# A change to a kernel

A Trainium2 kernel in Tile for eight cores. Each change is traced through the code before it is run; then its result is given, and at the end why.

## The inputs

From the reference program:

~~~python
kernel_name = 'mk_seq_postln_d1_jaxref_r8_38d937'
~~~

The reference program's inputs, by name, type and shape, before any split over the cores:

~~~text
L0_attn_u: bfloat16 [4, 1024, 128]
L0_attn_W_in: bfloat16 [256, 128]
L0_attn_log_lambda: bfloat16 [256]
L0_attn_W_out: bfloat16 [128, 256]
L0_attn_D: bfloat16 [128]
L0_ffn_ln1_w: bfloat16 [128]
L0_ffn_ln2_w: bfloat16 [128]
L0_ffn_Wq: bfloat16 [128, 128]
L0_ffn_bq: bfloat16 [128]
L0_ffn_Wk: bfloat16 [128, 32]
L0_ffn_bk: bfloat16 [32]
L0_ffn_Wv: bfloat16 [128, 32]
L0_ffn_bv: bfloat16 [32]
L0_ffn_qn_w: bfloat16 [8]
L0_ffn_kn_w: bfloat16 [8]
L0_ffn_Wg: bfloat16 [8, 8]
L0_ffn_bg: bfloat16 [8]
L0_ffn_Wo: bfloat16 [128, 128]
L0_ffn_bo: bfloat16 [128]
L0_ffn_Wr: bfloat16 [128, 8]
L0_ffn_br: bfloat16 [8]
L0_ffn_W1: bfloat16 [8, 128, 512]
L0_ffn_b1: bfloat16 [8, 512]
L0_ffn_W2: bfloat16 [8, 256, 128]
L0_ffn_b2: bfloat16 [8, 128]
~~~

## The kernel

This version passes the check below.

~~~python
import numpy as np
import ml_dtypes
import concourse.bass as bass
from concourse import mybir
BF = mybir.dt.bfloat16
F32 = mybir.dt.float32
I32 = mybir.dt.int32
ACTF = mybir.ActivationFunctionType
ALU = mybir.AluOpType
P = 128
NEG = -1.0e30
def input_shard_spec():
    return {"L0_attn_u": (("core_a", "core_b"), None, None)}
def _tables():
    inv_freq = 1.0 / 10000.0 ** (np.arange(0, 8, 2, dtype=np.float64) / 8.0)
    rope = np.zeros((2, P, 4, 2, 3, 8), np.float32)
    p = np.arange(P)
    for par in range(2):
        for c in range(4):
            toks = [128 * (2 * c + p // 64) + 64 * par + p % 64]
            for b in range(2):
                half = np.where(p < 64, par, 1 - par)
                toks.append(128 * (2 * c + b) + 64 * half + p % 64)
            for h in range(3):
                f = toks[h][:, None] * inv_freq[None, :]
                rope[par, :, c, 0, h, :] = np.concatenate([np.cos(f), np.cos(f)], 1)
                rope[par, :, c, 1, h, :] = np.concatenate([-np.sin(f), np.sin(f)], 1)
    kmask = np.zeros((2, P, 1), np.float32)
    kmask[0, 64:] = 1.0
    bdmask = (p[:, None] // 8 == p[None, :] // 8).astype(np.float32)
    rep = (np.arange(8)[:, None] == p[None, :] % 8).astype(np.float32)
    return rope, kmask, bdmask, rep
def kernel(tc, ins, outs):
    nc = tc.nc
    bf = ml_dtypes.bfloat16
    rope_np, kmask_np, bd_np, rep_np = _tables()
    rk_np = np.concatenate([rope_np.reshape(2, P, 192), kmask_np], 2)
    rope_d = nc.inline_tensor(rk_np.astype(bf), "rope_c")
    bd_d = nc.inline_tensor(bd_np.astype(bf), "bd_c")
    rep_d = nc.inline_tensor(rep_np.astype(bf), "rep_c")
    u, W_in, ll, W_out, D = (ins["L0_attn_" + n] for n in ("u", "W_in", "log_lambda", "W_out", "D"))
    (ln1_w, ln2_w, Wq, bq, Wk, bk, Wv, bv, qn_w, kn_w, Wg, bg, Wo, bo, Wr, br, W1, b1, W2, b2) = (
        ins["L0_ffn_" + n]
        for n in "ln1_w ln2_w Wq bq Wk bk Wv bv qn_w kn_w Wg bg Wo bo Wr br W1 b1 W2 b2".split()
    )
    out = outs[0]
    V, S, G, T = nc.vector, nc.scalar, nc.gpsimd, nc.tensor
    def col(ap):
        return ap[:].unsqueeze(1)
    def row(ap, n=P):
        return ap[:].partition_broadcast(n)
    with (
        tc.sbuf_pool(name="const", bufs=1) as cp,
        tc.sbuf_pool(name="work", bufs=2) as wp,
        tc.sbuf_pool(name="pt", bufs=4) as pp,
        tc.psum_pool(name="ps_s", bufs=2) as ps_s,
        tc.psum_pool(name="ps_a", bufs=1) as ps_a,
        tc.psum_pool(name="ps_m", bufs=3) as ps_m,
    ):
        def mm(o, l, r, start=True, stop=True, **k):
            return T.matmul(o, l, r, start=start, stop=stop, skip_group_check=True, **k)
        def psm(shape, dt=F32):
            return ps_m.tile(shape, dt, name="psm", tag="psm")
        def ct(shape, dt, name):
            return cp.tile(shape, dt, name=name)
        u_nat = ct([P, 8, P], BF, "u_nat")
        uv = u[0].rearrange("(b p) d -> p b d", p=P)
        win_nat = ct([P, 2, P], BF, "win_nat")
        wout_nat = ct([P, P, 2], BF, "wout_nat")
        llt = ct([P, 2], BF, "llt")
        Dt = ct([P, 1], BF, "Dt")
        l1 = ct([P, 2], BF, "l1")
        wqkv_n = ct([P, 192], BF, "wqkv_n")
        bqkv = ct([P, 192], BF, "bqkv")
        wqk = ct([P, 2, 8], BF, "wqk")
        rk = ct([P, 193], BF, "rk")
        sm8 = ct([8, 12], BF, "sm8")
        eyeb = ct([P, P], BF, "eyeb")
        eye = ct([P, P], F32, "eye")
        onec = ct([P, 1], BF, "onec")
        epsc = ct([P, 3], F32, "epsc")
        qpd = ct([P, 4, 4, 128], BF, "qpd")
        kpd = ct([P, 8, 128], BF, "kpd")
        vaug = ct([P, 8, 4, 9], BF, "vaug")
        lam = ct([P, 2], F32, "lam")
        oml = ct([P, 2], F32, "oml")
        el = ct([P, 2], F32, "el")
        winT = ct([P, 256], BF, "winT")
        uT = ct([P, 4, 2, 2, 64], BF, "uT")
        xs = [ct([P, 4, 2, 2, 64], BF, f"xs{h}") for h in range(2)]
        KT = ct([P, 8, 4, P], BF, "KT")
        Q4 = ct([P, 4, 4, P], BF, "Q4")
        x1b = ct([P, 4, P], F32, "x1b")
        x1s = ct([P, 4, P], F32, "x1s")
        rope = ct([P, 4, 2, 24, 8], BF, "rope")
        w8 = ct([P, 8], F32, "w8")
        woc = ct([P, 2, P], BF, "woc")
        wot = ct([P, 2, P], F32, "wot")
        wom = ct([P, 2], F32, "wom")
        Df = ct([P, 2], F32, "Df")
        dc = ct([P, P], BF, "dc")
        l1f = ct([P, 2], F32, "l1f")
        wqkv = ct([P, 192], BF, "wqkv")
        rep = ct([8, P], BF, "rep")
        bdm = ct([P, P], BF, "bdm")
        bo_b = ct([P, P], BF, "bo_b")
        wo_n = ct([P, P], BF, "wo_n")
        wr_n = ct([P, 8], BF, "wr_n")
        br_b = ct([P, 8], BF, "br_b")
        w1 = ct([P, 8, 512], BF, "w1")
        w2 = ct([P, 8, 2, P], BF, "w2")
        b1p = ct([16, 512], BF, "b1p")
        b2p = ct([16, P], BF, "b2p")
        one1 = ct([P, 1], F32, "one1")
        wgr = ct([8, 16, 8], BF, "wgr")
        wgbd = ct([P, P], BF, "wgbd")
        bgn = ct([P, 1], F32, "bgn")
        wrf = ct([P, 8], F32, "wrf")
        gather = [ct([P, 8, P], BF, f"gather{c}") for c in range(4)]
        mine = [ct([P, P], BF, f"mine{c}") for c in range(4)]
        rkv = rk[:, 0:192].rearrange("p (c t h d) -> p c t h d", c=4, t=2, h=3)
        kpv = kpd[:].rearrange("p b (g r) -> p b g r", g=4)
        qpv = qpd[:].rearrange("p c j (g r) -> p c (j g) r", g=4)
        spar = nc.gpsimd.partition_id() % 2
        tpar = nc.tensor.partition_id() % 2
        tpar = nc.tensor.snap(tpar)
        toth = nc.tensor.snap(1 - tpar)
        def half(t, c, sel):
            return t[:, c, :, bass.ds(sel, 1), :]
        def loads():
            D_ = nc.sync.dma_start
            D_(out=u_nat[:, 0:2, :], in_=uv[:, 0:2, :])
            nc.scalar.dma_start(out=llt[:], in_=ll[:].rearrange("(p h) -> p h", h=2))
            nc.scalar.dma_start(out=win_nat[:], in_=W_in[:, :].rearrange("(p h) d -> p h d", h=2))
            S.preload_act_table_set("natural_log_exp_and_others")
            D_(out=wout_nat[:], in_=W_out[:, :].rearrange("d (p h) -> d p h", h=2))
            nc.gpsimd.dma_start(out=Dt[:], in_=col(D))
            nc.gpsimd.dma_start(out=l1[:, 0:1], in_=col(ln1_w))
            nc.gpsimd.dma_start(
                out=rk[:], in_=rope_d[bass.ds(spar, 1), :, :].rearrange("o p a -> (o p) a"),
            )
            nc.gpsimd.dma_start(out=wqk[:, 0, :], in_=row(qn_w))
            nc.gpsimd.dma_start(out=wqk[:, 1, :], in_=row(kn_w))
            D_(out=u_nat[:, 2:4, :], in_=uv[:, 2:4, :])
            D_(out=wqkv_n[:, 0:128], in_=Wq[:, :])
            D_(out=wqkv_n[:, 128:160], in_=Wk[:, :])
            D_(out=wqkv_n[:, 160:192], in_=Wv[:, :])
            D_(out=u_nat[:, 4:6, :], in_=uv[:, 4:6, :])
            D_(out=bqkv[:, 0:128], in_=row(bq))
            D_(out=bqkv[:, 128:160], in_=row(bk))
            D_(out=bqkv[:, 160:192], in_=row(bv))
            D_(out=u_nat[:, 6:8, :], in_=uv[:, 6:8, :])
            D_(out=sm8[:, 2:3], in_=col(bg))
            D_(out=sm8[:, 3:11], in_=Wg[:, :])
            D_(out=rep[:], in_=rep_d[:, :])
            D_(out=bdm[:], in_=bd_d[:, :])
            D_(out=l1[:, 1:2], in_=col(ln2_w))
            D_(out=bo_b[:], in_=row(bo))
            D_(out=wo_n[:], in_=Wo[:, :])
            D_(out=wr_n[:], in_=Wr[:, :])
            D_(out=br_b[:], in_=row(br))
            D_(out=w1[:], in_=W1[:, :, :].rearrange("e d f -> d e f"))
            D_(out=w2[:], in_=W2[:, :, :].rearrange("e (h f) d -> f e h d", h=2))
            D_(out=b1p[0:8, :], in_=b1[:, :])
            D_(out=b2p[8:16, :], in_=b2[:, :])
        def expand_rope(c):
            for t in range(2):
                wr_ = wp.tile([P, 1, 8], F32, name="wr_")
                G.tensor_tensor(wr_[:, 0, :], rkv[:, c, t, 0, :], w8[:], ALU.mult)
                G.tensor_copy(rope[:, c, t, 0:16, :], wr_[:].to_broadcast([P, 16, 8]))
            for t in range(2):
                G.tensor_copy(
                    rope[:, c, t, 16:24, :].rearrange("p (b g) d -> p b g d", b=2),
                    rkv[:, c, t, 1:3, :].unsqueeze(2).to_broadcast([P, 2, 4, 8]),
                )
        heads = {}
        def head_in(c):
            hd = heads[c] = ps_s.tile([P, 2, 512], F32, name="hd", tag="sps")
            pt = hd[:, 0, :].bitcast(BF)
            for b in range(2):
                T.transpose(pt[:, 128 * b : 128 * b + 128], u_nat[:, 2 * c + b, :], eyeb[:])
            S.activation(uT[:, c].rearrange("p a b c -> p (a b c)"), pt[:, 0:256], ACTF.Copy)
        def head_proj(c):
            up = heads[c][:, 1, :].rearrange("p (h t) -> p h t", h=2)
            for h in range(2):
                mm(up[:, h, :], winT[:, 128 * h : 128 * h + 128], uT[:, c].rearrange("p a b c -> p (a b c)"))
        def scan(c, h):
            up = heads[c][:, 1, :].rearrange("p (h t) -> p h t", h=2)
            init = 0.0 if c == 0 else xs[h][:, c - 1, 1, 1, 63:64]
            V.tensor_tensor_scan(
                xs[h][:, c].rearrange("p a b c -> p (a b c)"),
                lam[:, h : h + 1].to_broadcast([P, 256]),
                up[:, h, :], init, ALU.mult, ALU.add,
            )
        def prep(c):
            zc = psm([P, 512])
            zcv = zc[:, 0:256].rearrange("p (b s i) -> p b s i", b=2, s=2)
            sels = ((0, tpar), (1, toth))
            for s_, sel in sels:
                mm(zcv[:, :, s_, :], dc[:], half(uT, c, sel), start=(s_ == 0), stop=False)
                mm(zcv[:, :, s_, :], eyeb[:], half(uT, c, sel), start=False, stop=False)
            for h in range(2):
                for s_, sel in sels:
                    mm(zcv[:, :, s_, :], woc[:, h, :], half(xs[h], c, sel), start=False, stop=(h == 1))
            yield
            z32 = wp.tile([P, 2, 2, 64], F32, name="z32")
            zv = z32[:].rearrange("p a b c -> p (a b c)")
            S.activation(zv, zc[:, 0:256], ACTF.Copy)
            yield
            zof = wp.tile([P, 2, 64], F32, name="zof")
            zcb = wp.tile([P, 3, 2, 64], BF, name="zcb")
            zcv2 = zcb[:].rearrange("p k b i -> p k (b i)")
            zsq = wp.tile([P, 3, 2, 64], BF, name="zsq")
            zsv = zsq[:].rearrange("p k b i -> p k (b i)")
            S.activation(zsq[:, 0:2].rearrange("p k b i -> p (k b i)"), zv, ACTF.Square)
            V.tensor_copy(zcb[:, 0:2].rearrange("p k b i -> p (k b i)"), zv)
            V.tensor_copy(zcb[:, 2], zcb[:, 0:2, 0, :])
            G.tensor_copy(zof[:], z32[:, :, 0, :])
            yield
            G.tensor_copy(zsq[:, 2], zsq[:, 0:2, 0, :])
            qk = zc
            st = zc[:, 256:259]
            zo = zc[:, 260:388]
            for b in range(2):
                mm(st[:, b : b + 1], zsv[:, b], onec[:])
            for b in range(2):
                o = qk[:, 128:256].rearrange("p (t b n) -> p b t n", t=2, b=2)[:, b]
                mm(o, zcv2[:, b], wqkv[:, 128:192].rearrange("p (t n) -> p t n", t=2))
            mm(qk[:, 0:128], zcv2[:, 2], wqkv[:, 0:128])
            mm(st[:, 2:3], zsv[:, 2], onec[:])
            yield
            vv = wp.tile([P, 4], F32, name="vv")
            S.activation(vv[:, 0:3], st, ACTF.Ln, scale=1.0 + 1e-6, bias=epsc[:, 0:1])
            av = wp.tile([P, 4], F32, name="av")
            S.activation(av[:, 0:3], vv[:, 0:3], ACTF.Exp, scale=-0.5)
            S.activation(vv[:, 3:4], st[:, 2:3], ACTF.Ln, bias=epsc[:, 1:2])
            S.activation(av[:, 3:4], vv[:, 3:4], ACTF.Exp, scale=-0.5)
            yield
            X = wp.tile([P, 192], BF, name="X")
            V.scalar_tensor_tensor(X[:, 0:128], qk[:, 0:128], av[:, 2:3], bqkv[:, 0:128], ALU.mult, ALU.add)
            for b in range(2):
                V.scalar_tensor_tensor(
                    X[:, 128 + 32 * b : 160 + 32 * b], qk[:, 128 + 32 * b : 160 + 32 * b], av[:, b : b + 1],
                    bqkv[:, 128:160], ALU.mult, ALU.add,
                )
            sq = wp.tile([P, 192], BF, name="sq")
            V.tensor_tensor(sq[:], X[:], X[:], ALU.mult)
            t1 = wp.tile([P, 192], BF, name="t1")
            V.tensor_tensor(t1[:], X[:], rope[:, c, 0].rearrange("p h d -> p (h d)"), ALU.mult)
            ss = wp.tile([P, 24], F32, name="ss")
            V.tensor_reduce(ss[:], sq[:].rearrange("p (h d) -> p h d", d=8), mybir.AxisListType.X, ALU.add)
            for b in range(2):
                V.scalar_tensor_tensor(
                    vaug[:, 2 * c + b, :, 0:8],
                    qk[:, 192 + 32 * b : 224 + 32 * b].rearrange("p (g d) -> p g d", d=8), av[:, b : b + 1],
                    bqkv[:, 160:192].rearrange("p (g d) -> p g d", d=8), ALU.mult, ALU.add,
                )
            yield
            T.transpose(zo, zof[:].rearrange("p b i -> p (b i)"), eye[:])
            S.activation(ss[:], ss[:], ACTF.Ln, scale=1.0 / 8, bias=epsc[:, 2:3])
            rr = wp.tile([P, 24], F32, name="rr")
            S.activation(rr[:], ss[:], ACTF.Exp, scale=-0.5)
            t2 = wp.tile([P, 192], BF, name="t2")
            t2v = t2[:].rearrange("p (h a d) -> p h a d", a=2, d=4)
            Xv = X[:].rearrange("p (h a d) -> p h a d", a=2, d=4)
            rv = rope[:, c, 1].rearrange("p h (a d) -> p h a d", a=2)
            for a in range(2):
                V.tensor_tensor(t2v[:, :, a, :], Xv[:, :, 1 - a, :], rv[:, :, a, :], ALU.mult)
            V.tensor_tensor(t1[:], t1[:], t2[:], ALU.add)
            yield
            V.tensor_tensor(
                kpv[:, 2 * c : 2 * c + 2, :, 0:8],
                t1[:, 128:192].rearrange("p (b g d) -> p b g d", b=2, d=8),
                rr[:, 16:24].rearrange("p (b g) -> p b g", b=2).unsqueeze(3).to_broadcast([P, 2, 4, 8]),
                ALU.mult,
            )
            V.tensor_tensor(
                qpd[:, c].rearrange("p j (g r) -> p j g r", g=4)[:, :, :, 0:8],
                t1[:, 0:128].rearrange("p (g j d) -> p j g d", j=4, d=8),
                rr[:, 0:16].rearrange("p (g j) -> p j g", j=4).unsqueeze(3).to_broadcast([P, 4, 4, 8]),
                ALU.mult,
            )
            V.tensor_scalar(x1s[:, c, :], zo, av[:, 3:4], None, ALU.mult)
            yield
            tk = psm([P, 1024], BF)
            tq = psm([P, 1024], BF)[:] if c == 0 else tk[:, 256:768]
            for b in range(2):
                T.transpose(tk[:, 128 * b : 128 * b + 128], kpd[:, 2 * c + b, :], eyeb[:])
            for j in range(4):
                T.transpose(tq[:, 128 * j : 128 * j + 128], qpd[:, c, j, :], eyeb[:])
            yield
            for g in range(4):
                r = slice(32 * g, 32 * g + 32)
                V.tensor_copy(KT[r, 2 * c : 2 * c + 2, g, :], tk[r, 0:256].rearrange("p (b k) -> p b k", b=2))
            S.activation(Q4[:, c].rearrange("p j q -> p (j q)"), tq[:, 0:512], ACTF.Copy)
            yield
        units = [(c, kb, gp) for c in range(4) for kb in range(2 * c + 2) for gp in range(2)]
        accs, prs, Os, spss = {}, {}, {}, {}
        def score(i):
            c, kb, gp = units[i]
            q0 = 64 if kb == 2 * c + 1 else 0
            sps = spss[i] = ps_s.tile([P, 2, 4, P], F32, name="sps", tag="sps")
            for gi in range(2):
                mm(sps[:, gi, :, q0:128], KT[:, kb, 2 * gp + gi, :], Q4[:, c, :, q0:128])
        def expo(i):
            c, kb, gp = units[i]
            q0 = 64 if kb == 2 * c + 1 else 0
            sps = spss.pop(i)
            pr = prs[i] = pp.tile([P, 2, 4, P], BF, name="pr")
            S.activation(
                pr[:].rearrange("p a j q -> p (a j) q")[:, :, q0:128],
                sps[:].rearrange("p a j q -> p (a j) q")[:, :, q0:128],
                ACTF.Exp,
            )
            if kb >= 2 * c:
                dq = pr[0:64].rearrange("p a j q -> p (a j) q")[:, :, q0 : q0 + 64]
                G.affine_select(
                    dq, dq, pattern=[[0, 8], [1, 64]], compare_op=ALU.is_ge, fill=0.0, base=0,
                    channel_multiplier=-1,
                )
        def weigh(i):
            c, kb, gp = units[i]
            q0 = 64 if kb == 2 * c + 1 else 0
            pr = prs.pop(i)
            if c not in accs:
                accs[c] = ps_a.tile([P, 16, 9], F32, name="acc", tag="acc")
            acc = accs[c]
            last = kb == 2 * c + 1
            for gi in range(2):
                g = 2 * gp + gi
                for j in range(4):
                    mm(
                        acc[q0:128, 4 * g + j, :], pr[:, gi, j, q0:128], vaug[:, kb, g, :],
                        start=(kb == 0 and g == 0 and j == 0), stop=last,
                    )
            if last and gp == 1:
                rden = wp.tile([P, 16], F32, name="rden")
                V.reciprocal(rden[:], acc[:, :, 8])
                O = Os[c] = wp.tile([P, 16, 8], BF, name="O")
                V.tensor_tensor(O[:], acc[:, :, 0:8], rden[:].unsqueeze(2).to_broadcast([P, 16, 8]), ALU.mult)
        def post(c):
            O = Os.pop(c)
            tail = c == 3
            pa = psm([P, 512])
            oT_ = pa[:, 0:64].bitcast(BF)
            T.transpose(oT_, O[:].rearrange("p h d -> p (h d)"), eyeb[:])
            G.tensor_tensor(x1b[:, c, :], x1s[:, c, :], bo_b[:], ALU.add)
            yield
            OT = wp.tile([P, P], BF, name="OT")
            V.tensor_copy(OT[:], oT_)
            yield
            gp_ = pa[:, 128:256]
            mm(gp_, wgbd[:], OT[:])
            yield
            tg = wp.tile([P, P], F32, name="tg")
            S.activation(tg[:], gp_, ACTF.Exp, bias=bgn[:], scale=-1.0)
            xT = psm([P, 512])[:, 0:128] if tail else pa[:, 0:128]
            mm(xT, x1b[:, c, :], eye[:], start=True, stop=False)
            yield
            V.tensor_scalar_add(tg[:], tg[:], 1.0)
            V.reciprocal(tg[:], tg[:])
            og = wp.tile([P, P], BF, name="og")
            V.tensor_tensor(og[:], tg[:], OT[:], ALU.mult)
            yield
            mm(xT, wo_n[:], og[:], start=False, stop=True)
            ao = pa[:, 256:384]
            mm(ao, og[:], wo_n[:])
            yield
            xTf = wp.tile([P, P], F32, name="xTf")
            S.activation(xTf[:], xT, ACTF.Copy)
            x2 = wp.tile([P, P], F32, name="x2")
            V.tensor_tensor(x2[:], ao, x1b[:, c, :], ALU.add)
            junk = wp.tile([P, P], F32, name="junk")
            ms = wp.tile([P, 1], F32, name="ms")
            V.tensor_tensor_reduce(
                out=junk[:], in0=x2[:], in1=x2[:], op0=ALU.mult, op1=ALU.add, scale=1.0 / P, scalar=1e-6,
                accum_out=ms[:],
            )
            yield
            lg = pa[:, 384:392]
            mm(lg, xTf[:], wrf[:])
            r2 = wp.tile([P, 1], F32, name="r2")
            lm = wp.tile([P, 1], F32, name="lm")
            s2 = wp.tile([P, 1], F32, name="s2")
            S.activation(lm[:], ms[:], ACTF.Ln)
            S.activation(r2[:], lm[:], ACTF.Exp, scale=-0.5)
            S.activation(s2[:], lm[:], ACTF.Exp, scale=0.5)
            xTb = wp.tile([P, P], BF, name="xTb")
            V.tensor_scalar(xTb[:], xTf[:], l1f[:, 1:2], None, ALU.mult)
            x12 = wp.tile([P, P], F32, name="x12")
            G.tensor_tensor(x12[:], x1s[:, c, :], x2[:], ALU.add)
            yield
            lgs = wp.tile([P, 8], F32, name="lgs")
            V.scalar_tensor_tensor(lgs[:], lg, r2[:], br_b[:], ALU.mult, ALU.add)
            mx = wp.tile([P, 1], F32, name="mx")
            V.tensor_reduce(mx[:], lgs[:], mybir.AxisListType.X, ALU.max)
            eq = wp.tile([P, 8], F32, name="eq")
            V.tensor_scalar(eq[:], lgs[:], mx[:], None, ALU.is_ge)
            cnt = wp.tile([P, 8], F32, name="cnt")
            V.tensor_tensor_scan(cnt[:], one1[:].to_broadcast([P, 8]), eq[:], 0.0, ALU.mult, ALU.add)
            yield
            oh = wp.tile([P, 16], BF, name="oh")
            V.scalar_tensor_tensor(oh[:, 0:8], cnt[:], 1.0, eq[:], ALU.is_equal, ALU.mult)
            V.tensor_scalar(oh[:, 8:16], oh[:, 0:8], r2[:], None, ALU.mult)
            yield
            mk = wp.tile([P, 8, P], BF, name="mk")
            hm = wp.tile([P, 8, P], BF, name="hm")
            if tail:
                mbs = ps_s.tile([P, 2, 4, P], F32, name="mbs", tag="sps")
                mb = [mbs[:, 0], mbs[:, 1]]
            else:
                mb = [None, None]
            def mask(i):
                if not tail:
                    t = psm([P, 4, P])
                    mb[i] = t[:]
                for e in range(4):
                    k = 8 + 4 * i + e
                    mm(mb[i][:, e, :], oh[:, k : k + 1].to_broadcast([P, P]), eyeb[:])
            def mask_out(i):
                S.activation(mk[:, 4 * i : 4 * i + 4, :], mb[i], ACTF.Copy)
            def mask_in(i):
                V.tensor_tensor(
                    hm[:, 4 * i : 4 * i + 4, :], mk[:, 4 * i : 4 * i + 4, :],
                    xTb[:].unsqueeze(1).to_broadcast([P, 4, P]), ALU.mult,
                )
            mask(0)
            yield
            mask_out(0)
            mask(1)
            oT = pa[:, 400:464].bitcast(BF)
            T.transpose(oT[0:16, :], oh[:], eyeb[:])
            yield
            mask_in(0)
            ohT = wp.tile([16, P], BF, name="ohT")
            V.tensor_copy(ohT[:], oT[0:16, :])
            mask_out(1)
            yield
            uu = psm([P, 4, P])
            mask_in(1)
            for e in range(8):
                for f in range(4):
                    mm(uu[:, f, :], w1[:, e, 128 * f : 128 * f + 128], hm[:, e, :],
                       start=(e == 0 and f == 0), stop=False)
                if e % 2 == 1:
                    yield
            for f in (2, 3, 0, 1):
                mm(uu[:, f, :], b1p[:, 128 * f : 128 * f + 128], ohT[:], start=False, stop=True)
            yy = pa[:, 0:128]
            mm(yy, ohT[:], b2p[:], start=True, stop=False)
            yield
            tt = wp.tile([P, 2, P], F32, name="tt")
            S.activation(tt[:], uu[:, 2:4, :], ACTF.Exp, scale=-1.0)
            yield
            V.tensor_scalar_add(tt[:], tt[:], 1.0)
            V.reciprocal(tt[:], tt[:])
            act = wp.tile([P, 2, P], BF, name="act")
            V.tensor_tensor(act[:], tt[:], uu[:, 0:2, :], ALU.mult)
            yield
            am = wp.tile([P, 2, 8, P], BF, name="am")
            for h in range(2):
                V.tensor_tensor(
                    am[:, h], mk[:], act[:, h, :].unsqueeze(1).to_broadcast([P, 8, P]), ALU.mult
                )
                yield
                for e in range(8):
                    mm(yy, am[:, h, e, :], w2[:, e, h, :], start=False, stop=(h == 1 and e == 7))
            yield
            z2 = wp.tile([P, P], F32, name="z2")
            V.scalar_tensor_tensor(z2[:], yy, s2[:], x12[:], ALU.mult, ALU.add)
            bs = wp.tile([P, 6], F32, name="bs")
            V.bn_stats(bs[:], z2[:])
            mv = wp.tile([P, 2], F32, name="mv")
            V.bn_aggr(mv[:], bs[:])
            yield
            rf = wp.tile([P, 1], F32, name="rf")
            S.activation(rf[:], mv[:, 1:2], ACTF.Ln, bias=epsc[:, 1:2])
            S.activation(rf[:], rf[:], ACTF.Exp, scale=-0.5)
            yield
            V.tensor_scalar(mine[c][:], z2[:], mv[:, 0:1], rf[:], ALU.subtract, ALU.mult)
            send(c)
            yield
        ov = out[:, :, :].rearrange("b (c h s i) d -> c h i b s d", c=4, h=2, s=2)
        def send(c):
            with tc.collective(replica_groups=[list(range(8))], shared_outs=[gather[c][:]], sems=1) as cc:
                (recv,) = cc.sems
                inc = cc.remote_dma_broadcast_einops(gather[c][:], mine[c][:], remote_sem=recv, repeat="R p f -> S p R f")
                cc.wait_inc(recv, inc, acquire=[gather[c][:]])
            for h in range(2):
                for s_ in range(2):
                    (nc.sync, nc.scalar if c == 3 else nc.sync)[s_].dma_start(
                        out=ov[c, h, :, :, s_, :],
                        in_=gather[c][64 * h : 64 * h + 64].rearrange("p (b s) d -> p b s d", s=2)[:, :, s_, :],
                    )
        def late_weights():
            pt = psm([P, 512])
            V.tensor_copy(wgr[:], sm8[:, 3:11].unsqueeze(1).to_broadcast([8, 16, 8]))
            mm(pt[:, 0:128], rep[:], wgr[:].rearrange("p a b -> p (a b)"))
            mm(pt[:, 128:129], rep[:], sm8[:, 2:3])
            V.tensor_tensor(wgbd[:], pt[:, 0:128], bdm[:], ALU.mult)
            V.tensor_scalar(bgn[:], pt[:, 128:129], -1.0, None, ALU.mult)
            V.tensor_copy(l1f[:, 1:2], l1[:, 1:2])
            V.tensor_scalar(wrf[:], wr_n[:], l1f[:, 1:2], None, ALU.mult)
        def step(g, n=1):
            for _ in range(n):
                next(g, None)
        E_ = mybir.EngineType
        with tc.manual_schedule(engines={E_.PE, E_.Activation, E_.DVE, E_.Pool}):
            V.memset(eyeb[:], 0.0)
            G.affine_select(eyeb[:], eyeb[:], pattern=[[-1, P]], compare_op=ALU.not_equal, fill=1.0, base=0,
                            channel_multiplier=1)
            V.memset(onec[:], 1.0 / P)
            for k, e in enumerate((1e-11, 1e-5, 1e-6)):
                V.memset(epsc[:, k : k + 1], e)
            V.memset(b1p[:], 0.0)
            V.memset(b2p[:], 0.0)
            V.memset(one1[:], 1.0)
            loads()
            V.memset(kpd[:], 0.0)
            V.memset(qpd[:], 0.0)
            V.tensor_copy(eye[:], eyeb[:])
            head_in(0)
            pt = psm([P, 1024], BF)
            for h in range(2):
                T.transpose(pt[:, 128 * h : 128 * h + 128], win_nat[:, h, :], eyeb[:])
            V.tensor_copy(winT[:], pt[:, 0:256])
            S.activation(el[:], llt[:], ACTF.Exp, scale=-1.0)
            V.tensor_scalar_add(el[:], el[:], 1.0)
            V.reciprocal(lam[:], el[:])
            V.tensor_scalar(oml[:], lam[:], -1.0, 1.0, ALU.mult, ALU.add)
            head_proj(0)
            pt = psm([P, 1024], BF)
            for h in range(2):
                T.transpose(pt[:, 128 * h : 128 * h + 128], wout_nat[:, :, h], eyeb[:])
            for h in range(2):
                S.activation(wot[:, h, :], pt[:, 128 * h : 128 * h + 128], ACTF.Copy, scale=oml[:, h : h + 1],
                             accum_out=wom[:, h : h + 1])
            scan(0, 0)
            V.tensor_copy(Df[:, 0:1], Dt[:])
            V.tensor_scalar(Df[:, 1:2], Dt[:], 1.0 / P, 1.0 / P, ALU.mult, ALU.add)
            V.tensor_scalar(dc[:], eye[:], Df[:, 0:1], Df[:, 1:2], ALU.mult, ALU.subtract)
            scan(0, 1)
            V.tensor_scalar(wom[:], wom[:], 1.0 / P, None, ALU.mult)
            for h in range(2):
                V.tensor_scalar(woc[:, h, :], wot[:, h, :], wom[:, h : h + 1], None, ALU.subtract)
            head_in(1)
            head_proj(1)
            for c in range(4):
                for h in range(2):
                    G.memset(qpv[64 * h : 64 * h + 64, c, :, 9 + 2 * c + h], NEG)
            G.memset(kpv[:, :, :, 8], 1.0)
            for b in range(8):
                G.tensor_copy(kpv[:, b, :, 9 + b], rk[:, 192:193].to_broadcast([P, 4]))
            G.memset(vaug[:, :, :, 8], 1.0)
            G.tensor_tensor(w8[:], wqk[:, 0, :], wqk[:, 1, :], ALU.mult)
            G.tensor_scalar(w8[:], w8[:], 8.0 ** -0.5, None, ALU.mult)
            expand_rope(0)
            pr_ = [prep(c) for c in range(4)]
            step(pr_[0])
            V.tensor_copy(l1f[:, 0:1], l1[:, 0:1])
            V.tensor_scalar(wqkv[:], wqkv_n[:], l1f[:, 0:1], None, ALU.mult)
            scan(1, 0)
            step(pr_[0])
            step(pr_[0])
            V.memset(KT[:, 0:4], 0.0)
            head_in(2)
            head_proj(2)
            step(pr_[0])
            expand_rope(1)
            scan(1, 1)
            step(pr_[0])
            step(pr_[1])
            step(pr_[0])
            step(pr_[1])
            step(pr_[0])
            step(pr_[1])
            step(pr_[0])
            step(pr_[1])
            step(pr_[0])
            scan(2, 0)
            head_in(3)
            head_proj(3)
            step(pr_[1])
            step(pr_[0])
            scan(2, 1)
            step(pr_[0])
            scan(3, 0)
            scan(3, 1)
            G.memset(KT[:, 4:8], 0.0)
            expand_rope(2)
            expand_rope(3)
            late = iter((late_weights,))
            n = len(units)
            posts = {}
            first = {c: [i for i in range(n) if units[i][0] == c][0] for c in range(4)}
            score(0)
            for i in range(n):
                c = units[i][0]
                expo(i)
                if i + 1 < n:
                    if units[i + 1][0] != c:
                        step(pr_[c + 1], 20)
                    score(i + 1)
                if i >= 2:
                    weigh(i - 2)
                    if units[i - 2][0] != units[i - 1][0]:
                        for k in list(posts):
                            step(posts.pop(k), 60)
                        posts[units[i - 2][0]] = post(units[i - 2][0])
                if i == 5:
                    late_weights()
                if c == 0:
                    step(pr_[1], 2)
                    step(pr_[2], 1)
                elif c == 1:
                    step(pr_[2], 1)
                elif c == 2:
                    step(pr_[3], 1)
                for k in sorted(posts):
                    step(posts[k], 2 if k == c - 1 else 2)
            weigh(n - 2)
            weigh(n - 1)
            for k in sorted(posts):
                step(posts[k], 40)
            step(post(3), 40)
~~~

## The check

Each version is built for the chip and then run in the instruction-level simulator with its race detector on. The run must end, and the outputs must be finite and agree with the reference within bounds. A version can fail by a data race, a semaphore race, a deadlock, NaN or inf, wrong values, a read of memory that it has not written, or a refusal by the build. The simulator fills memory that was never written with NaN and refuses most reads of bytes that still belong to an earlier tile. Tile gives a tile its slot at its first write; tiles of one tag take their slots in the order in which the code first writes them, while other ready work may be reordered; a deadlock over slots is found when the kernel is built. The race detector takes semaphore waits and drains, with what follows from them, as order. Queue order serves between TensorE's matmuls and transposes, except in the row-tile case below; on another engine it does not order a compute instruction's write after an earlier compute instruction's read, whatever the distance. It also counts as data races, when nothing orders them, two engines on one PSUM bank and 32-partition quadrant, reads included; two matmuls from different row tiles of one tiling mode into one bank and quadrant; and two Pool instructions in which different Q7 cores both read or both write the same 16 partitions, the cores being counted from each operand's start partition. A wait on an engine's compute instruction covers its earlier compute instructions. Most reads of SBUF or PSUM bytes last written under another tensor's name are refused, padding included.

## Change 1, to the kernel above

~~~diff
--- before.py
+++ after.py
@@ -193,6 +193,7 @@
                 up[:, h, :], init, ALU.mult, ALU.add,
             )
         def prep(c):
+            yield 1
             zc = psm([P, 512])
             zcv = zc[:, 0:256].rearrange("p (b s i) -> p b s i", b=2, s=2)
             sels = ((0, tpar), (1, toth))
@@ -202,11 +203,11 @@
             for h in range(2):
                 for s_, sel in sels:
                     mm(zcv[:, :, s_, :], woc[:, h, :], half(xs[h], c, sel), start=False, stop=(h == 1))
-            yield
+            yield 1
             z32 = wp.tile([P, 2, 2, 64], F32, name="z32")
             zv = z32[:].rearrange("p a b c -> p (a b c)")
             S.activation(zv, zc[:, 0:256], ACTF.Copy)
-            yield
+            yield 0
             zof = wp.tile([P, 2, 64], F32, name="zof")
             zcb = wp.tile([P, 3, 2, 64], BF, name="zcb")
             zcv2 = zcb[:].rearrange("p k b i -> p k (b i)")
@@ -216,7 +217,7 @@
             V.tensor_copy(zcb[:, 0:2].rearrange("p k b i -> p (k b i)"), zv)
             V.tensor_copy(zcb[:, 2], zcb[:, 0:2, 0, :])
             G.tensor_copy(zof[:], z32[:, :, 0, :])
-            yield
+            yield 1
             G.tensor_copy(zsq[:, 2], zsq[:, 0:2, 0, :])
             qk = zc
             st = zc[:, 256:259]
@@ -228,14 +229,14 @@
                 mm(o, zcv2[:, b], wqkv[:, 128:192].rearrange("p (t n) -> p t n", t=2))
             mm(qk[:, 0:128], zcv2[:, 2], wqkv[:, 0:128])
             mm(st[:, 2:3], zsv[:, 2], onec[:])
-            yield
+            yield 1
             vv = wp.tile([P, 4], F32, name="vv")
             S.activation(vv[:, 0:3], st, ACTF.Ln, scale=1.0 + 1e-6, bias=epsc[:, 0:1])
             av = wp.tile([P, 4], F32, name="av")
             S.activation(av[:, 0:3], vv[:, 0:3], ACTF.Exp, scale=-0.5)
             S.activation(vv[:, 3:4], st[:, 2:3], ACTF.Ln, bias=epsc[:, 1:2])
             S.activation(av[:, 3:4], vv[:, 3:4], ACTF.Exp, scale=-0.5)
-            yield
+            yield 0
             X = wp.tile([P, 192], BF, name="X")
             V.scalar_tensor_tensor(X[:, 0:128], qk[:, 0:128], av[:, 2:3], bqkv[:, 0:128], ALU.mult, ALU.add)
             for b in range(2):
@@ -255,8 +256,9 @@
                     qk[:, 192 + 32 * b : 224 + 32 * b].rearrange("p (g d) -> p g d", d=8), av[:, b : b + 1],
                     bqkv[:, 160:192].rearrange("p (g d) -> p g d", d=8), ALU.mult, ALU.add,
                 )
-            yield
+            yield 1
             T.transpose(zo, zof[:].rearrange("p b i -> p (b i)"), eye[:])
+            yield 1
             S.activation(ss[:], ss[:], ACTF.Ln, scale=1.0 / 8, bias=epsc[:, 2:3])
             rr = wp.tile([P, 24], F32, name="rr")
             S.activation(rr[:], ss[:], ACTF.Exp, scale=-0.5)
@@ -267,7 +269,7 @@
             for a in range(2):
                 V.tensor_tensor(t2v[:, :, a, :], Xv[:, :, 1 - a, :], rv[:, :, a, :], ALU.mult)
             V.tensor_tensor(t1[:], t1[:], t2[:], ALU.add)
-            yield
+            yield 0
             V.tensor_tensor(
                 kpv[:, 2 * c : 2 * c + 2, :, 0:8],
                 t1[:, 128:192].rearrange("p (b g d) -> p b g d", b=2, d=8),
@@ -281,19 +283,19 @@
                 ALU.mult,
             )
             V.tensor_scalar(x1s[:, c, :], zo, av[:, 3:4], None, ALU.mult)
-            yield
+            yield 1
             tk = psm([P, 1024], BF)
             tq = psm([P, 1024], BF)[:] if c == 0 else tk[:, 256:768]
             for b in range(2):
                 T.transpose(tk[:, 128 * b : 128 * b + 128], kpd[:, 2 * c + b, :], eyeb[:])
             for j in range(4):
                 T.transpose(tq[:, 128 * j : 128 * j + 128], qpd[:, c, j, :], eyeb[:])
-            yield
+            yield 1
             for g in range(4):
                 r = slice(32 * g, 32 * g + 32)
                 V.tensor_copy(KT[r, 2 * c : 2 * c + 2, g, :], tk[r, 0:256].rearrange("p (b k) -> p b k", b=2))
             S.activation(Q4[:, c].rearrange("p j q -> p (j q)"), tq[:, 0:512], ACTF.Copy)
-            yield
+            yield 1
         units = [(c, kb, gp) for c in range(4) for kb in range(2 * c + 2) for gp in range(2)]
         accs, prs, Os, spss = {}, {}, {}, {}
         def score(i):
@@ -341,31 +343,34 @@
         def post(c):
             O = Os.pop(c)
             tail = c == 3
+            yield 1
             pa = psm([P, 512])
             oT_ = pa[:, 0:64].bitcast(BF)
             T.transpose(oT_, O[:].rearrange("p h d -> p (h d)"), eyeb[:])
             G.tensor_tensor(x1b[:, c, :], x1s[:, c, :], bo_b[:], ALU.add)
-            yield
+            yield 1
             OT = wp.tile([P, P], BF, name="OT")
             V.tensor_copy(OT[:], oT_)
-            yield
+            yield 1
             gp_ = pa[:, 128:256]
             mm(gp_, wgbd[:], OT[:])
-            yield
+            xT = psm([P, 512])[:, 0:128] if tail else pa[:, 0:128]
+            if tail:
+                mm(xT, x1b[:, c, :], eye[:], start=True, stop=False)
+            yield 1
             tg = wp.tile([P, P], F32, name="tg")
             S.activation(tg[:], gp_, ACTF.Exp, bias=bgn[:], scale=-1.0)
-            xT = psm([P, 512])[:, 0:128] if tail else pa[:, 0:128]
-            mm(xT, x1b[:, c, :], eye[:], start=True, stop=False)
-            yield
-            V.tensor_scalar_add(tg[:], tg[:], 1.0)
-            V.reciprocal(tg[:], tg[:])
+            S.activation(tg[:], tg[:], ACTF.Ln, bias=1.0)
+            S.activation(tg[:], tg[:], ACTF.Exp, scale=-1.0)
             og = wp.tile([P, P], BF, name="og")
             V.tensor_tensor(og[:], tg[:], OT[:], ALU.mult)
-            yield
+            yield 1
+            if not tail:
+                mm(xT, x1b[:, c, :], eye[:], start=True, stop=False)
             mm(xT, wo_n[:], og[:], start=False, stop=True)
             ao = pa[:, 256:384]
             mm(ao, og[:], wo_n[:])
-            yield
+            yield 1
             xTf = wp.tile([P, P], F32, name="xTf")
             S.activation(xTf[:], xT, ACTF.Copy)
             x2 = wp.tile([P, P], F32, name="x2")
@@ -376,7 +381,9 @@
                 out=junk[:], in0=x2[:], in1=x2[:], op0=ALU.mult, op1=ALU.add, scale=1.0 / P, scalar=1e-6,
                 accum_out=ms[:],
             )
-            yield
+            xTb = wp.tile([P, P], BF, name="xTb")
+            V.tensor_scalar(xTb[:], xTf[:], l1f[:, 1:2], None, ALU.mult)
+            yield 1
             lg = pa[:, 384:392]
             mm(lg, xTf[:], wrf[:])
             r2 = wp.tile([P, 1], F32, name="r2")
@@ -385,11 +392,9 @@
             S.activation(lm[:], ms[:], ACTF.Ln)
             S.activation(r2[:], lm[:], ACTF.Exp, scale=-0.5)
             S.activation(s2[:], lm[:], ACTF.Exp, scale=0.5)
-            xTb = wp.tile([P, P], BF, name="xTb")
-            V.tensor_scalar(xTb[:], xTf[:], l1f[:, 1:2], None, ALU.mult)
             x12 = wp.tile([P, P], F32, name="x12")
             G.tensor_tensor(x12[:], x1s[:, c, :], x2[:], ALU.add)
-            yield
+            yield 1
             lgs = wp.tile([P, 8], F32, name="lgs")
             V.scalar_tensor_tensor(lgs[:], lg, r2[:], br_b[:], ALU.mult, ALU.add)
             mx = wp.tile([P, 1], F32, name="mx")
@@ -398,11 +403,10 @@
             V.tensor_scalar(eq[:], lgs[:], mx[:], None, ALU.is_ge)
             cnt = wp.tile([P, 8], F32, name="cnt")
             V.tensor_tensor_scan(cnt[:], one1[:].to_broadcast([P, 8]), eq[:], 0.0, ALU.mult, ALU.add)
-            yield
             oh = wp.tile([P, 16], BF, name="oh")
             V.scalar_tensor_tensor(oh[:, 0:8], cnt[:], 1.0, eq[:], ALU.is_equal, ALU.mult)
             V.tensor_scalar(oh[:, 8:16], oh[:, 0:8], r2[:], None, ALU.mult)
-            yield
+            yield 1
             mk = wp.tile([P, 8, P], BF, name="mk")
             hm = wp.tile([P, 8, P], BF, name="hm")
             if tail:
@@ -424,62 +428,70 @@
                     hm[:, 4 * i : 4 * i + 4, :], mk[:, 4 * i : 4 * i + 4, :],
                     xTb[:].unsqueeze(1).to_broadcast([P, 4, P]), ALU.mult,
                 )
-            mask(0)
-            yield
-            mask_out(0)
-            mask(1)
             oT = pa[:, 400:464].bitcast(BF)
             T.transpose(oT[0:16, :], oh[:], eyeb[:])
-            yield
-            mask_in(0)
+            mask(0)
+            yield 1
+            mask_out(0)
             ohT = wp.tile([16, P], BF, name="ohT")
             V.tensor_copy(ohT[:], oT[0:16, :])
+            mask_in(0)
+            yield 1
+            mask(1)
+            yield 1
             mask_out(1)
-            yield
+            mask_in(1)
+            yield 1
             uu = psm([P, 4, P])
-            mask_in(1)
-            for e in range(8):
+            def up_(e):
                 for f in range(4):
                     mm(uu[:, f, :], w1[:, e, 128 * f : 128 * f + 128], hm[:, e, :],
                        start=(e == 0 and f == 0), stop=False)
-                if e % 2 == 1:
-                    yield
+            for e in range(3):
+                up_(e)
+            yield 1
+            yield 1
+            for e in range(3, 6):
+                up_(e)
+            yield 1
+            yield 1
+            for e in range(6, 8):
+                up_(e)
             for f in (2, 3, 0, 1):
                 mm(uu[:, f, :], b1p[:, 128 * f : 128 * f + 128], ohT[:], start=False, stop=True)
             yy = pa[:, 0:128]
             mm(yy, ohT[:], b2p[:], start=True, stop=False)
-            yield
+            yield 1
             tt = wp.tile([P, 2, P], F32, name="tt")
             S.activation(tt[:], uu[:, 2:4, :], ACTF.Exp, scale=-1.0)
-            yield
-            V.tensor_scalar_add(tt[:], tt[:], 1.0)
-            V.reciprocal(tt[:], tt[:])
+            S.activation(tt[:], tt[:], ACTF.Ln, bias=1.0)
+            S.activation(tt[:], tt[:], ACTF.Exp, scale=-1.0)
             act = wp.tile([P, 2, P], BF, name="act")
             V.tensor_tensor(act[:], tt[:], uu[:, 0:2, :], ALU.mult)
-            yield
+            yield 1
             am = wp.tile([P, 2, 8, P], BF, name="am")
             for h in range(2):
+                yield 1
                 V.tensor_tensor(
                     am[:, h], mk[:], act[:, h, :].unsqueeze(1).to_broadcast([P, 8, P]), ALU.mult
                 )
-                yield
+                yield 1
                 for e in range(8):
                     mm(yy, am[:, h, e, :], w2[:, e, h, :], start=False, stop=(h == 1 and e == 7))
-            yield
+            yield 1
             z2 = wp.tile([P, P], F32, name="z2")
             V.scalar_tensor_tensor(z2[:], yy, s2[:], x12[:], ALU.mult, ALU.add)
             bs = wp.tile([P, 6], F32, name="bs")
             V.bn_stats(bs[:], z2[:])
             mv = wp.tile([P, 2], F32, name="mv")
             V.bn_aggr(mv[:], bs[:])
-            yield
+            yield 1
             rf = wp.tile([P, 1], F32, name="rf")
             S.activation(rf[:], mv[:, 1:2], ACTF.Ln, bias=epsc[:, 1:2])
             S.activation(rf[:], rf[:], ACTF.Exp, scale=-0.5)
-            yield
+            yield 1
             V.tensor_scalar(mine[c][:], z2[:], mv[:, 0:1], rf[:], ALU.subtract, ALU.mult)
             send(c)
-            yield
         ov = out[:, :, :].rearrange("b (c h s i) d -> c h i b s d", c=4, h=2, s=2)
         def send(c):
             with tc.collective(replica_groups=[list(range(8))], shared_outs=[gather[c][:]], sems=1) as cc:
@@ -504,6 +516,9 @@
         def step(g, n=1):
             for _ in range(n):
                 next(g, None)
+        def advance(g):
+            while next(g, 1) == 0:
+                pass
         E_ = mybir.EngineType
         with tc.manual_schedule(engines={E_.PE, E_.Activation, E_.DVE, E_.Pool}):
             V.memset(eyeb[:], 0.0)
@@ -557,6 +572,8 @@
             expand_rope(0)
             pr_ = [prep(c) for c in range(4)]
             step(pr_[0])
+            step(pr_[1])
+            step(pr_[0])
             V.tensor_copy(l1f[:, 0:1], l1[:, 0:1])
             V.tensor_scalar(wqkv[:], wqkv_n[:], l1f[:, 0:1], None, ALU.mult)
             scan(1, 0)
@@ -589,37 +606,30 @@
             G.memset(KT[:, 4:8], 0.0)
             expand_rope(2)
             expand_rope(3)
-            late = iter((late_weights,))
             n = len(units)
-            posts = {}
-            first = {c: [i for i in range(n) if units[i][0] == c][0] for c in range(4)}
+            gens = [(0, pr_[1]), (2, pr_[2]), (11, pr_[3])]
+            starts = {0: 0, 1: 0, 2: 0}
             score(0)
             for i in range(n):
                 c = units[i][0]
+                if i == 8:
+                    late_weights()
+                live = [g for t, g in gens if i >= t]
+                for g in live:
+                    advance(g)
                 expo(i)
                 if i + 1 < n:
                     if units[i + 1][0] != c:
                         step(pr_[c + 1], 20)
                     score(i + 1)
-                if i >= 2:
-                    weigh(i - 2)
-                    if units[i - 2][0] != units[i - 1][0]:
-                        for k in list(posts):
-                            step(posts.pop(k), 60)
-                        posts[units[i - 2][0]] = post(units[i - 2][0])
-                if i == 5:
-                    late_weights()
-                if c == 0:
-                    step(pr_[1], 2)
-                    step(pr_[2], 1)
-                elif c == 1:
-                    step(pr_[2], 1)
-                elif c == 2:
-                    step(pr_[3], 1)
-                for k in sorted(posts):
-                    step(posts[k], 2 if k == c - 1 else 2)
-            weigh(n - 2)
+                if i >= 1:
+                    weigh(i - 1)
+                    k = units[i - 1][0]
+                    if k != c:
+                        gens.append((i + (4 if k == 1 else 1), post(k)))
+                for g in live:
+                    advance(g)
             weigh(n - 1)
-            for k in sorted(posts):
-                step(posts[k], 40)
-            step(post(3), 40)
+            for t, g in gens:
+                step(g, 60)
+            step(post(3), 60)
~~~

### Trace

1. The diff, hunk by hunk.
 - `prep`: gains an empty first segment and `yield 0/1` values; the `zo` transpose becomes its own segment. Touches `zc`, `tk`, `tq` (tag `psm`, 3 slots).
 - `post`, start: an empty segment follows `Os.pop(c)`. The `xT` opening matmul moves: for the tail beside `gp_`, otherwise to just before `wo_n`.
 - `post`, sigmoid and `tt`: `V.tensor_scalar_add` and `V.reciprocal` become ScalarE `Ln` (bias 1.0) and `Exp` (scale -1.0).
 - `xTb` moves one segment earlier; the `cnt` and `oh` segments merge.
 - Masks: `oT` goes first, and `mask(1)` comes after `mask_in(0)`. `uu` runs in groups of 3, 3 and 2 experts.
 - `am`, `z2`: extra empty segments; the last `yield` goes.
 - `advance(g)` is added: it runs segments until one yields nonzero or the generator ends.
 - Setup: one more step each for `pr_[1]` and `pr_[0]`.
 - Main loop: `weigh(i - 1)` replaces `weigh(i - 2)`; `gens` replaces `posts`; `late_weights()` moves from `i == 5` to `i == 8`.

2. Setup step counts. `prep` now has segments p0 (empty), p1 `zc`, p2 `z32`, p3 squares, p4 matmuls, p5 `av`, p6 `X`, p7 `zo`, p8 `t2`, p9 `kpd`/`qpd`/`x1s`, p10 `tk`, p11 `KT`/`Q4`. Steps of `pr_[0]` before the loop: 2, then 2, 1, 5, 1, 1, which is 12, so p0 to p11 all run and `score(0)` finds `Q4[:, 0]` and KT blocks 0 and 1. `pr_[1]` gets 1 + 4 + 1 = 6 steps, p0 to p5. Its p1 comes after `scan(1, 1)`, and p6 comes after `expand_rope(1)`. Both hold.

3. Slots of `psm` in setup. `zc` of 0 is last read in p9, and `zc` of 1 is written from its p1. At p10 of prep 0, `tk` and `tq` join `zc` of 1: three tiles, three slots. No wait points forward.

4. Units: c=0 has 4 (i = 0..3), c=1 has 8 (4..11), c=2 has 12 (12..23), c=3 has 16 (24..39). `weigh(i - 1)` reads `prs` filled by `expo(i - 1)` one trip earlier, after the `affine_select`. `score(i + 1)` reuses the `sps` slot of `i - 1`, whose `expo` has already been issued. `acc` of c=0 is last read in `weigh(3)` at i=4, and `acc` of c=1 is first written in `weigh(4)` at i=5. These close. `weigh(39)` is issued after the loop.

5. Early loop trips, two `advance` calls per live generator.
 - i=0: pr1 p6, p7. i=1: p8+p9, p10.
 - i=2: pr1 p11 and pr2 p0; then pr2 p1.
 - i=3: pr2 p2+p3; `score(4)` needs `Q4[:, 1]`, written at i=2; then p4.
 - i=4: pr2 p5+p6. `weigh(3)` writes `Os[0]`; `k = 0`, `c = 1`, so `gens.append((i + (4 if k == 1 else 1), post(k)))` gives start 5. Then pr2 p7.
 - i=5: `live` holds post 0.

6. Segments of `post`: q0 `Os.pop`; q1 `pa` and `T.transpose(oT_, ...)`; q2 `OT`; q3 `mm(gp_, wgbd[:], OT[:])`; q4 `S.activation(tg[:], gp_, ACTF.Exp, bias=bgn[:], scale=-1.0)`; q5 `xT` and `ao`; q6 `xTf`, `xTb`; q7 `lg` with `wrf`. Every one ends in `yield 1`, so each `advance` runs exactly one. Post 0: i=5 runs q0, q1; i=6 runs q2, q3; i=7 runs q4, q5; i=8 runs q6, q7.

7. Question: who writes `wgbd` and `bgn` before q3 and q4? The only writers are in `late_weights`: `V.tensor_tensor(wgbd[:], pt[:, 0:128], bdm[:], ALU.mult)` and `V.tensor_scalar(bgn[:], pt[:, 128:129], -1.0, None, ALU.mult)`. The only call is `if i == 8: late_weights()`. No memset covers either tile, and no DMA in `loads` names them.
 - q3 reads `wgbd` at i=6 and q4 reads `bgn` at i=7, both traced before the writes at i=8. Dependencies are recorded in code order, so the later write is ordered after the read and cannot serve it. PE and Activation also sit under `tc.manual_schedule`.
 - Before the change, `weigh(3)` fell at i=5, post 0 was created there, and `late_weights()` ran at i=5 ahead of the first step of post 0. The change both starts the post's matmul at i=6 and delays the weights to i=8.

8. Cross-check of the trip count. If one more empty segment stood before q3, it would fall at i=7, still before i=8. Starting at 5 with two segments per trip, q3 is the fourth segment, so it is the second call of i=6. The `4 if k == 1` delay applies only to post 1. The finding stands: the stationary operand of the `gp_` matmul is a tile that nothing has written.
 - `wrf` and `l1f[:, 1:2]` are read at i=8 by q6 and q7, after `late_weights()` at the top of that trip, so those two are safe.

9. Remaining `psm` slots.
 - At i=5 prep 2 writes `tk` in p10, then post 0 writes `pa`: two live. At i=8: `pa` and the `late_weights` `pt`.
 - `mask(0)` is q9 (i=9), `mask(1)` q11 (i=10), each freed one segment later in q10 and q12. At i=11 prep 3 writes `zc`, then post 0 writes `uu` in q13: `pa`, `zc`, `uu`, three.
 - Post 1 starts at i=16 with `pa`; post 0 is at q22 by then, its `uu` freed at q18. Post 2 starts at i=25 and writes `pa` after post 1's q18. Never more than three, so no slot deadlock appears.

10. PSUM accumulation. In q5 the non-tail `xT` opens with `start=True` and is followed directly by its `wo_n` matmul; `ao` opens only after that. The Trainium skill's PSUM page says a first matmul clears the has_written bits of its bank and quadrants but not the data, so the finished `gp_` and `xT` keep their values. The tail's `xT` opens in q3 in its own `psm` tile, so `ao` cannot clear its bits. `yy` opens after the last other start in `pa`. No fault here.

11. New ScalarE operations: `Ln` of `tg + 1`, then `Exp` with scale -1, gives 1/(1+tg), in place on F32 SBUF, with `tt` treated alike. `Exp` and `Ln` share the preloaded set. How the builder holds the bias 1.0 is not in the printed lines.

12. Forecast. The `wgbd` read at i=6 precedes its only write at i=8 on every schedule, with `bgn` a trip later as a second case. The matmul would meet bytes never written, or the build would meet a tile with no written contents; either way the fault is a read before write. NaN in later values would be a consequence of it, so the read ranks first.

Verdict before the run: it reads memory that it has not written, or goes out of bounds (chance of passing: 3 in 100).

### Result

The version read memory that it had not written, or went out of bounds.

~~~text
concourse.bass_interp.WorkerFailure: Worker process crashed during simulation: 1 (exit code 1), 2 (exit code 1), 3 (exit code 1), 4 (exit code 1), 5 (exit code 1), 6 (exit code 1), 7 (exit code 1), 8 (exit code 1)
Worker 1 raised RuntimeError: Attempt to read data for sbuf tensor wgbd_162 (id: 56) accessed memory that's uninitialized
(The other workers' errors are in this exception's `raised`, and on stderr.)
~~~

## Trying a fix

Step 7 found it: the message's `wgbd_162` is the `wgbd` tile, read by the `gp_` matmul of post 0 at i=6, while `late_weights()` writes it only at i=8. The call must come before post 0 reads `wgbd` or `bgn`; i=5 restores the earlier trip.

~~~diff
--- before.py
+++ after.py
@@ -613,5 +613,5 @@
             for i in range(n):
                 c = units[i][0]
-                if i == 8:
+                if i == 5:
                     late_weights()
                 live = [g for t, g in gens if i >= t]
~~~

At i=5 `late_weights()` precedes every segment of post 0, so `wgbd`, `bgn`, `wrf` and `l1f[:, 1:2]` are written before their reads. Its `pt` joins only the `zc` of prep 2, and both are last read before `pa` needs a slot, so three `psm` slots suffice. The rest of the change was built but not simulated to its end, so a hidden race or wrong value remains possible. Chance of passing: 88 in 100.

The patched version passed the check.

The run confirms that `late_weights()` at i=5 lets the simulated program end within bounds; the patched version was not run on a chip. The patch cures the fault, since the weights now exist before post 0 uses them. It gives up only the change's delay of that call to i=8. By the code order, the top of trip 6 would also do. The changed hunks passed together, so none is proven alone.

## Why change 1 failed

What decides is the order of the code: Tile records dependencies in that order, so a read traced ahead of the only write of its tile cannot be ordered after it.

In the kernel before the change, `late_weights()` stood ahead of post 0's first step in the same trip.

On a chip (not run) the matmul would load whatever bytes `wgbd`'s SBUF held, giving a wrong gate for block 0, so the fault is real there too.

The trace in hindsight. The forecast was right. Step 7 decided it, and steps 5 and 6 supplied the trip count, which recounts correctly. Step 9 recounts correctly too: `weigh(11)` runs at i=12, so start 16 puts post 1's empty q0 and its `pa` transpose q1 at i=16, and two segments per trip from i=5 put post 0's q22 and q23 in that same trip, after `uu` was last read in q18 at i=14. Step 1 is loose in "`am`, `z2`: extra empty segments": the `yield 1` at the head of the `am` loop adds one empty segment, before the first product, and for the second product it only splits it from the matmuls ahead of it; `z2` gains none. Nothing in the verdict rests on that line. Step 7 is wrong in saying that the change starts the post's matmul at i=6. Before the change, post 0 was created at i=5 and ran two segments per trip, and `gp_` was its third segment, so that matmul already stood at i=6; the read of `bgn` stood there too and now falls at i=7. Only the delay of `late_weights()` from i=5 to i=8 makes the fault. The patched version passed, which settles the doubts on slots, accumulation and the bias 1.0 in steps 9 to 11, for the simulator only.

To carry over. When a change moves a one-time weight preparation to a later trip or re-paces the generators that use it, count segments per trip to the first read of each prepared tile and compare that trip with the one holding its only write.
